# A change to a kernel

A Trainium2 kernel in raw Bass. Each change is traced through the code before it is run; then its result is given, and at the end why.

## The inputs

From the reference program:

~~~python
kernel_name = 'mk_seq_postln_d1_jaxref_r8_814f01'
~~~

The reference program's inputs, by name, type and shape:

~~~text
L0_attn_x: float32 [16, 512, 128]
L0_attn_Wq: float32 [128, 1024]
L0_attn_Wk: float32 [128, 1024]
L0_attn_Wv: float32 [128, 1024]
L0_attn_Wg: float32 [128, 1024]
L0_attn_Wo: float32 [1024, 128]
L0_ffn_lin0_w: float32 [128, 128]
L0_ffn_lin0_b: float32 [128]
L0_ffn_swi1_w1: float32 [128, 128]
L0_ffn_swi1_b1: float32 [128]
L0_ffn_swi1_w2: float32 [128, 128]
L0_ffn_swi1_b2: float32 [128]
L0_ffn_gate_w: float32 [8, 128]
L0_ffn_exp_w1: float32 [8, 128, 128]
L0_ffn_exp_w3: float32 [8, 128, 128]
L0_ffn_exp_w2: float32 [8, 128, 128]
L0_ffn_sh_w1: float32 [128, 256]
L0_ffn_sh_w3: float32 [128, 256]
L0_ffn_sh_w2: float32 [256, 128]
L0_ffn_lin1_w: float32 [128, 128]
L0_ffn_lin1_b: float32 [128]
L0_ffn_swi2_w1: float32 [128, 128]
L0_ffn_swi2_b1: float32 [128]
L0_ffn_swi2_w2: float32 [128, 128]
L0_ffn_swi2_b2: float32 [128]
~~~

## The kernel

This version passes the check below. Parts that the changes do not touch are left out, as marked.

~~~python
import concourse.bass as bass
from concourse import mybir
from contextlib import ExitStack
def gated_linear_attention_and_moe_block(
    nc: bass.Bass,
    x: bass.AP,
    Wq: bass.AP,
    Wk: bass.AP,
    Wv: bass.AP,
    Wg: bass.AP,
    Wo: bass.AP,
    lin0_w: bass.AP,
# ... lines 13 to 31 left out
):
# ... lines 33 to 35 left out
    i32 = mybir.dt.int32
    ALU = mybir.AluOpType
    ACT = mybir.ActivationFunctionType
    AX = mybir.AxisListType
    B, T, D = x.shape
    H = Wq.shape[1] // D
    C = 128
    NC = T // C
    HP = 2
    NP = H // HP
    G = HP * NC
    W = HP * T
    E, _, FH = exp_w1.shape
    NS = sh_w1.shape[1] // FH
    NE = E + NS
# ... lines 51 to 59 stand in the diff
            return ctx.enter_context(nc.sbuf_tensor(name, shape, dt))
        def sem(name):
            return ctx.enter_context(nc.semaphore(name))
        banks = [ctx.enter_context(nc.psum_tensor(f"bank{n}", [128, 512], fp32)) for n in range(8)]
        wq, wk, wg, wvo = ([sb(f"{n}_{part}", [128, H * D], f32r) for part in ("hi", "lo")]
                           for n in ("wq", "wk", "wg", "wvo"))
        ew1, ew3 = ([sb(f"{n}_{part}", [128, NE * FH], f32r) for part in ("hi", "lo")] for n in ("ew1", "ew3"))
        swf = [sb(f"swf_{part}", [128, 2 * 2 * D], f32r) for part in ("hi", "lo")]
        ew2 = [sb(f"ew2_{part}", [128, NE * D], f32r) for part in ("hi", "lo")]
        ew_raw = sb("ew_raw", [128, 3, NE * FH])
        ew1_raw, ew3_raw, ew2_raw = (ew_raw[:, i, :] for i in range(3))
        PARTS = 3
        spread = sb("spread", [PARTS * E, E, 128], bf16)
        eye_bf = sb("eye_bf", [128, 128], bf16)
        gate_rows = sb("gate_rows", [E, D])
        gate_t = sb("gate_t", [128, C])
        lin_b = sb("lin_b", [128, 2])
        swi_b = sb("swi_b", [128, 4])
        swf_b = sb("swf_b", [128, 4])
# ... lines 79 to 86 stand in the diff
        x_nat = sb("x_nat", [128, NC, D])
        xT = [sb(f"xT_{part}", [128, T], f32r) for part in ("hi", "lo")]
        qq_sb = [sb(f"qq_sb{i}", [128, 2, W]) for i in range(2)]
        q_sb = [t[:, 0, :] for t in qq_sb]
        qd_sb = [t[:, 1, :] for t in qq_sb]
        e_sb = sb("e_sb", [128, W // 2])
        k_sb = [sb(f"k_sb{i}", [128, W]) for i in range(2)]
# ... lines 94 to 99 stand in the diff
        sq_lo = sb("sq_lo", [128, 2 * HP, T], bf16)
        kt_sb = sb("kt_sb", [128, HP, NC - 1, 128])
        s_sb = sb("s_sb", [128, HP, NC - 1, D])
        ss_sb = sb("ss_sb", [128, 16])
        rn_sb = [sb(f"rn_sb{i}", [128, 2, HP, NC]) for i in range(2)]
        raw = {"wq": q_sb[0], "wk": q_sb[1], "wg": k_sb[0]}
        wv_raw = k_sb[1]
        wvT = a_sb[1]
        linT = tot_sb[1]
        wo = qd_sb[0][:, :].rearrange("p (h d) -> p h d", h=H)
        lin = qd_sb[1][:, 0:2 * D].rearrange("p (i d) -> p i d", i=2)
        swi = qd_sb[1][:, 2 * D:6 * D].rearrange("p (i n) -> p i n", i=2)
# ... lines 112 to 118 left out
        xt_sb = [[w[:, i * T:(i + 1) * T] for w in wg] for i in range(2)]
        r_sb = [w[:, 0:T] for w in wvo]
        xt32 = k_sb[1][:, 0:T]
# ... lines 122 to 124 left out
        comb_t = sb("comb_t", [PARTS * E, T], bf16)
# ... lines 126 to 128 left out
        gt, eq, eqe = (qd_sb[0][:, n * NC * E * E:(n + 1) * NC * E * E].rearrange("p (t j) -> p t j", j=E) for n in range(3))
# ... lines 130 to 133 left out
        gc_part = [[(wq, wk)[i // 2][part][:, i % 2 * T:(i % 2 + 1) * T] for i in range(4)] for part in range(2)]
        gc = [v_sb[i // 2][:, i % 2 * HP:(i % 2 + 1) * HP, :].rearrange("p c d -> p (c d)") for i in range(4)]
        sg = [sq_sb[:, i, :] for i in range(2)]
        gu = [t[:, :, :, :].rearrange("p h c d -> p (h c d)")[:, 0:T] for t in (kt_sb, s_sb)]
        s2, h_sb = (q_sb[0][:, i * T:(i + 1) * T] for i in range(2))
        s1 = q_sb[1][:, 0:T]
        o_sb = [k_sb[0][:, i * T:(i + 1) * T].rearrange("p (c d) -> p c d", c=NC) for i in range(2)]
        fold_ps = [banks[6], banks[7]]
        pj = [banks[0], banks[1]]
        sc = [banks[2], banks[3]]
# ... lines 144 to 159 left out
        const_dve = sem("const_dve")
# ... lines 161 to 178 left out
        rb_full = sem("rb_full")
        qn_done = sem("qn_done")
        q1_done = sem("q1_done")
        e_done = sem("e_done")
        k_up = sem("k_up")
        q_up = sem("q_up")
        tot_pool = sem("tot_pool")
        tot_done = sem("tot_done")
# ... lines 187 to 192 stand in the diff
        s_done = sem("s_done")
        av_done = sem("av_done")
        res_done = sem("res_done")
        ln_chain = sem("ln_chain")
        ve_done = sem("ve_done")
        rstd_done = sem("rstd_done")
        x1_done = sem("x1_done")
        out_done = [sem(f"out_done{i}") for i in range(2)]
# ... lines 201 to 235 left out
        def await_count(eng, s, count):
            if not (isinstance(count, int) and count <= 0):
                eng.wait_ge(s, count)
        def halves(ap, m):
            return ap.rearrange("p (n two m) -> p n two m", two=2, m=m)
# ... lines 241 to 245 left out
        def block_product(eng, ops, par, P, n):
# ... lines 247 to 249 left out
            else:
                before, count = (tot_pool, P * 2 + n) if n <= 2 else (tot_done, P * 5 + n - 2)
                eng.wait_ge(before, count)
            src = tot(par, m).rearrange("p (n two) -> p n two", two=2)
            ops.tensor_tensor(tot(par, 2 * m), src[:, :, 0], src[:, :, 1], ALU.mult).then_inc(tot_pool if n < 2 else tot_done, 1)
        def even_odd(ap):
            v = ap.rearrange("p (n k i) -> p n k i", k=2, i=2)
            return v[:, :, 0, :], v[:, :, 1, :]
# ... lines 258 to 265 stand in the diff
        @block.sync
        def _(sp):
            sp.dma_start(x_nat[:, :, :], x[0].rearrange("(c t) d -> t c d", t=C)).then_inc(xn_in, 16)
            for name, w in (("wq", Wq), ("wk", Wk), ("wg", Wg)):
                sp.dma_start(raw[name][:, :], w).then_inc(raw_in[name], 16)
            sp.dma_start(wv_raw[:, :], Wv).then_inc(w_in, 16)
            sp.dma_start(wo[:, :, :], Wo.rearrange("(h v) d -> v h d", v=D)).then_inc(w_in, 16)
            sp.dma_start(lin[:, 0, :], lin0_w).then_inc(w_in, 16)
# ... lines 274 to 283 left out
            sp.dma_start(x_all[:, :, :], x.rearrange("b (c t) d -> t (b c) d", t=C)).then_inc(x_in, 16)
            for dst, routed, shared in ((ew1_raw, exp_w1, sh_w1), (ew3_raw, exp_w3, sh_w3)):
                sp.dma_start(dst[:, 0:E * FH].rearrange("p (e f) -> p e f", e=E), routed.rearrange("e d f -> d e f")).then_inc(x_in, 16)
                sp.dma_start(dst[:, E * FH:NE * FH], shared).then_inc(x_in, 16)
# ... lines 288 to 290 left out
            def next_x(b):
                sp.wait_ge(xt_full, b)
                sp.dma_start(x_nat[:, :, :], x[bass.ds(b, 1)].rearrange("a (c t) d -> t (a c) d", t=C)).then_inc(xn_in, 16)
# ... lines 294 to 305 left out
            def store(n, par):
                sp.wait_ge(x1_done, B + n + 1)
                sp.dma_start(out[bass.ds(n, 1)].rearrange("a (c t) d -> t (a c) d", t=C), o_sb[par][:, :, :]).then_inc(out_done[par], 16)
# ... lines 309 to 319 left out
        def pool_setup(pool):
            nc.gpsimd.memset(ident[:, :], 0.0).then_inc(ident_done, 1)
            pool.wait_ge(ident_done, 1)
            nc.gpsimd.affine_select(out=ident[:, :], in_=ident[:, :], compare_op=ALU.not_equal, fill=1.0,
                                    base=0, pattern=[[-1, 128]], channel_multiplier=1).then_inc(ident_done, 1)
            nc.gpsimd.memset(ones[:, :], 1.0).then_inc(const_pool, 1)
            nc.gpsimd.memset(ones_wide[:, :], 1.0).then_inc(const_pool, 1)
            nc.gpsimd.memset(mask_half[:, :, :], 1.0).then_inc(const_pool, 1)
# ... lines 328 to 334 left out
            for i, m in enumerate((2, 4, 8, 16)):
                view = mask_half[:, i, :].rearrange("p (n m) -> p n m", m=m)
# ... lines 337 to 339 left out
                pool.wait_ge(const_pool, 12 + i)
                nc.gpsimd.affine_select(out=spread[:, :, :], in_=spread[:, :, :], compare_op=ALU.not_equal, fill=1.0,
                                        base=-i * E, pattern=[[-1, E], [0, 128]], channel_multiplier=1).then_inc(const_pool, 1)
            for i, m in enumerate((2, 4, 8, 16)):
                view = mask_half[:, i, :].rearrange("p (n m) -> p n m", m=m)
                nc.gpsimd.affine_select(out=view, in_=view, compare_op=ALU.is_ge, fill=0.0,
                                        base=m - 1, pattern=[[2 * m, 64 // m], [0, m]], channel_multiplier=-1).then_inc(const_pool, 1)
        CONST_POOL = 19
# ... lines 348 to 353 stand in the diff
                    pool.wait_ge(sq_full, P * 4 + n + 1)
                    pool.wait_ge(sq_top, P * 4 + n + 1)
                    nc.gpsimd.tensor_tensor(sq_lo[:, n, :], sq_sb[:, n % 2, :], sq_hi[:, n, :], ALU.subtract).then_inc(sq_done, 1)
                def inverse_norms(i):
                    pool.wait_ge(ss_evac, P * 2 + i + 1)
                    nc.gpsimd.tensor_tensor(rn_sb[par][:, i, :, :].rearrange("p h c -> p (h c)"), ss_sb[:, i * G:(i + 1) * G],
                                            expo[:, 0:G], ALU.pow).then_inc(rn_done, 1)
                for n in range(2 * HP - 1):
# ... lines 362 to 364 left out
                await_count(pool, q1_done, (P - 1) * 3)
# ... lines 366 to 401 left out
        def _(pe):
            def transposes_of_x(n):
                pe.wait_ge(xn_in, (n + 1) * 16)
                await_count(pe, qn_done, n * NP * HP - 1)
                for c in range(NC):
                    mm = nc.tensor.transpose(nb_ps[:, c * C:(c + 1) * C], x_nat[:, c, :], ident[:, :])
                mm.then_inc(xt_full, 1)
# ... lines 409 to 415 left out
            def project(p, P, w, n):
                bank = bank_of(P, n)
                col = (p * HP + n % HP) * D
                if n < HP:
                    three_passes(bank[:, :].rearrange("p (n k i) -> p n k i", k=2, i=2), lambda i: w[i][:, col:col + D],
                                 lambda i: xT[i][:, :].rearrange("p (n i k) -> p n k i", k=2, i=2)).then_inc(pj_full, 1)
                else:
                    three_passes(bank[:, :], lambda i: w[i][:, col:col + D], lambda i: xT[i][:, :]).then_inc(pj_full, 1)
            def project_values(p, P, n):
                bank = bank_of(P, 6 + n)
                for i in range(2):
                    c = 2 * n + i
                    mm = three_passes(bank[:, i * HP * D:(i + 1) * HP * D], lambda k: xT[k][:, c * C:(c + 1) * C],
                                      lambda k: wvo[k][:, p * HP * D:(p + 1) * HP * D])
                mm.then_inc(pj_full, 1)
            def sums_of_squares(P, i, n_x):
# ... lines 432 to 438 left out
                for h in range(HP):
                    for c in range(NC):
                        col = (h * NC + c) * SS
                        for part, sq in enumerate((sq_hi, sq_lo)):
                            mm = nc.tensor.matmul((nb_ps, su_ps)[i][:, col:col + SS], sq[:, i * HP + h, c * C:(c + 1) * C],
                                                  ones[:, :], start=part == 0, stop=part == 1)
                mm.then_inc(ss_full, 1)
            def spread_norms(par, P):
                pe.wait_ge(rn_done, P * 2 + 1)
                await_count(pe, s_done, (P - 1) * HP * (NC - 1))
                for h, bank in enumerate((nb_ps, kt_ps)):
                    for c in range(NC):
                        mm = nc.tensor.transpose(bank[:, c * C:(c + 1) * C],
# ... lines 452 to 491 stand in the diff
                    pe.wait_ge(k_up, (P + 1) * 6)
                    if not last:
                        pe.wait_ge(qn_done, (P + 2) * HP)
                else:
                    pe.wait_ge(kt_evac, P * HP + 1)
                for c in range(NC - 1):
                    lo = h * T + c * C
                    mm = nc.tensor.transpose(kt_ps[:, c * C:(c + 1) * C], k_sb[par][:, lo:lo + C], ident[:, :])
                mm.then_inc(kt_full, 1)
            def state_updates(par, P, h):
                pe.wait_ge(kt_evac, P * HP + h + 1)
                pe.wait_ge(pj_evac, (P + 1) * 8)
                if h == 0:
                    await_count(pe, s_done, P * HP * (NC - 1))
                    pe.wait_ge(ss_evac, 2 * (P + 1))
                for c in range(NC - 1):
                    mm = nc.tensor.matmul((su_ps, kt_ps)[h][:, c * D:(c + 1) * D], kt_sb[:, h, c, :],
                                          v_sb[par][:, c, h * D:(h + 1) * D], start=True, stop=True)
# ... lines 510 to 516 stand in the diff
                    await_count(pe, res_done, b)
                for c in range(NC):
                    nc.tensor.matmul(y_ps[:, c * D:(c + 1) * D], at_sb[par][:, h * NC + c, :], v_sb[par][:, c, h * D:(h + 1) * D],
                                     start=p == 0 and h == 0 and c == 0, stop=False, skip_group_check=True)
            def outputs_of_state(p, P, h):
                par = p % 2
                pe.wait_ge(s_done, (P + 1) * HP * (NC - 1))
                pe.wait_ge(q_up, (P + 1) * 6)
                for c in range(1, NC):
                    lo = h * T + c * C
                    mm = nc.tensor.matmul(y_ps[:, c * D:(c + 1) * D], qd_sb[par][:, lo:lo + C], s_sb[:, h, c - 1, :],
                                          start=False, stop=p == NP - 1 and h == HP - 1 and c == NC - 1, skip_group_check=True)
                mm.then_inc(av_done, 1)
# ... lines 530 to 541 left out
            for n in range(2):
                for i in range(4):
                    h = 4 * n + i
                    mm = nc.tensor.transpose(fold_ps[n][:, i * D:(i + 1) * D], wv_raw[:, h * D:(h + 1) * D], ident[:, :])
                mm.then_inc(fold_pe, 1)
            for i in range(2):
                nc.tensor.transpose(sc[0][:, i * D:(i + 1) * D], lin[:, i, :], ident[:, :])
            nc.tensor.transpose(sc[0][:, 2 * D:2 * D + E], gate_rows[:, :], ident[0:E, 0:E]).then_inc(fold_pe, 1)
            for i in range(2):
                for n in range(2):
                    mm = nc.tensor.matmul(sc[1][:, 2 * i + n:2 * i + n + 1], swi[:, i, n * D:(n + 1) * D],
                                          lin_b[:, i:i + 1], start=True, stop=True)
            mm.then_inc(fold_pe, 1)
            sums_of_squares(0, 0, 1)
            pe.wait_ge(fold_sb, 4)
            for n in range(2):
                for i in range(4):
                    h = 4 * n + i
                    mm = nc.tensor.matmul(fold_ps[n][:, i * D:(i + 1) * D],
                                          wvT[:, (n * 4 + i) * D:(n * 4 + i + 1) * D], wo[:, h, :], start=True, stop=True)
                mm.then_inc(fold_pe, 1)
            for i in range(2):
                mm = nc.tensor.matmul(sc[0][:, i * 2 * D:(i + 1) * 2 * D], linT[:, i * D:(i + 1) * D], swi[:, i, :],
                                      start=True, stop=True)
            mm.then_inc(fold_pe, 1)
# ... lines 567 to 570 left out
            for n in range(2):
                project_values(0, 0, n)
            scores(0, 0, 0)
            def body(b, first=False, last=False):
                for p, P, has_prev, has_next in slots(b, first, last):
                    par = p % 2
                    prev_p, next_p = (p - 1) % NP, (p + 1) % NP
                    n_x = b + 2 if p == NP - 1 else b + 1
# ... lines 579 to 585 stand in the diff
                        if p == NP - 1:
                            pe.wait_ge(xt_evac, n_x)
                            pe.wait_ge(x_lo, n_x)
                            project(next_p, P + 1, wq, 0)
                            transposes_of_k(1 - par, P - 1, 1)
                        project(next_p, P + 1, wq, 1)
                    if has_prev and not (has_next and p == NP - 1):
                        transposes_of_k(1 - par, P - 1, 1)
# ... lines 594 to 597 left out
                    scores(par, P, 3)
# ... lines 599 to 603 left out
                    scores(par, P, 4)
# ... lines 605 to 609 left out
                    scores(par, P, 5)
# ... lines 611 to 615 left out
                    scores(par, P, 6)
# ... lines 617 to 621 left out
                    scores(par, P, 7)
                    if has_next:
                        scores(1 - par, P + 1, 0)
# ... lines 625 to 637 left out
            def head_x(n):
                pe.wait_ge(nat_in, (n + 1) * 16)
                for c in range(NC):
                    mm = nc.tensor.transpose(h0_ps[:, c * C:(c + 1) * C], x_nat[:, c, :], ident[:, :])
                mm.then_inc(f_x1T, 1)
# ... lines 643 to 648 left out
            def head_gate(n, par):
                pe.wait_ge(v_xt32, n + 1)
                for c in range(NC):
                    mm = nc.tensor.matmul(h0_ps[:, c * C:(c + 1) * C], xt32[:, c * C:(c + 1) * C], gate_t[:, :],
                                          start=True, stop=True)
                mm.then_inc(f_gate, 1)
            def weights_t(n):
                pe.wait_ge(v_comb, n + 1)
                for c in range(NC):
                    mm = nc.tensor.matmul(h0_ps[0:PARTS * E, c * C:(c + 1) * C],
                                          comb_parts[:, c, :, :].rearrange("p i e -> p (i e)"), eye_bf[:, :], start=True, stop=True)
                mm.then_inc(f_ct, 1)
# ... lines 661 to 690 left out
            def tail_h(n):
                pe.wait_ge(v_h, n + 1)
                for c in range(NC):
                    mm = nc.tensor.transpose(h0_ps[:, c * C:(c + 1) * C], h_sb[:, c * C:(c + 1) * C], ident[:, :])
                mm.then_inc(f_hT, 1)
# ... lines 696 to 726 left out
                        if e == 6 and has_next:
                            if has_prev:
                                pe.wait_ge(res_done, B + n)
                            head_gate(n + 1, 1 - par)
            pe.wait_ge(res_done, B)
            head_x(0)
            head_z(0)
            head_gate(0, 0)
# ... lines 735 to 741 stand in the diff
            ffn(B - 2, last=True)
            for e in range(NE - LAG, NE):
                down(B - 1, 1, e)
            tail_z(B - 1)
            tail_h(B - 1)
        @block.scalar
        def _(act):
            def take_xT(n):
                act.wait_ge(xt_full, n + 1)
                await_count(act, pj_full, n * NP * 8)
                nc.scalar.activation(xT[0][:, :], nb_ps[:, :], ACT.Copy).then_inc(xt_evac, 1)
            def take_tile(par, P, n):
                act.wait_ge(pj_full, P * 8 + n + 1)
                if n == 0:
                    await_count(act, qk_full, (P - 1) * STEPS)
                if n == HP:
                    await_count(act, kt_full, (P - 1) * HP)
                dst = (q_sb, k_sb)[n // HP][par]
                nc.scalar.activation(dst[:, (n % HP) * T:(n % HP + 1) * T], pj[n % 2][:, :], ACT.Copy).then_inc(pj_evac, 1)
            def square(par, P, n):
# ... lines 762 to 764 left out
                src = (q_sb, k_sb)[n // HP][par][:, (n % HP) * T:(n % HP + 1) * T]
                nc.scalar.activation(sq_sb[:, n % 2, :], src, ACT.Square).then_inc(sq_full, 1)
                nc.scalar.activation(sq_hi[:, n, :], src, ACT.Square).then_inc(sq_top, 1)
            def take_gate(par, P):
                for h in range(HP):
                    act.wait_ge(pj_full, P * 8 + 5 + h)
                    if h == 0:
                        await_count(act, q1_done, (P - 1) * 3)
# ... lines 773 to 775 left out
                    nc.scalar.activation(a_sb[par][:, h * T:(h + 1) * T], pj[h][:, :], ACT.Sigmoid).then_inc(pj_evac, 1)
            def take_values(par, P, n):
                act.wait_ge(rn_done, (P + 1) * 2)
                await_count(act, av_done, (P - 1) * HP)
                act.wait_ge(pj_full, P * 8 + 7 + n)
                for i in range(2):
                    for h in range(HP):
                        c = 2 * n + i
                        at = (i * HP + h) * D
                        last = nc.scalar.activation(v_sb[par][:, c, h * D:(h + 1) * D], pj[n][:, at:at + D],
                                                    ACT.Copy, scale=rn_sb[par][:, 1, h, c:c + 1])
                last.then_inc(pj_evac, 1)
            def take_kT(P, h):
                act.wait_ge(kt_full, P * HP + h + 1)
                await_count(act, su_full, (P - 1) * HP + h + 1)
                nc.scalar.activation(kt_sb[:, h, :, :].rearrange("p c k -> p (c k)"), kt_ps[:, 0:(NC - 1) * C],
                                     ACT.Copy).then_inc(kt_evac, 1)
            def first_states(P):
                act.wait_ge(su_full, (P + 1) * HP)
# ... lines 795 to 809 stand in the diff
                act.wait_ge(raw_in[name], 16)
                nc.scalar.activation(w[0][:, :], raw[name][:, :], ACT.Copy).then_inc(w_hi, 1)
            act.wait_ge(w_lo, 3)
            for n in range(2 * HP):
                take_tile(0, 0, n)
                square(0, 0, n)
            act.wait_ge(w_in, W_ALL)
            for n in range(2):
                act.wait_ge(fold_pe, n + 1)
                nc.scalar.activation(wvT[:, n * 4 * D:(n + 1) * 4 * D], fold_ps[n][:, :], ACT.Copy).then_inc(fold_sb, 1)
            act.wait_ge(fold_pe, 3)
            nc.scalar.activation(linT[:, 0:2 * D], sc[0][:, 0:2 * D], ACT.Copy).then_inc(fold_sb, 1)
            nc.scalar.activation(gate_t[:, 0:E], sc[0][:, 2 * D:2 * D + E], ACT.Copy).then_inc(fold_sb, 1)
            for n in range(2):
                act.wait_ge(fold_pe, n + 5)
                nc.scalar.activation(wvo[0][:, n * 4 * D:(n + 1) * 4 * D], fold_ps[n][:, :], ACT.Copy).then_inc(w_hi, 1)
            act.wait_ge(fold_pe, 7)
            nc.scalar.activation(swf[0][:, :], sc[0][:, :], ACT.Copy).then_inc(w_hi, 1)
# ... lines 828 to 830 left out
            def high_experts(n):
                act.wait_ge(x_in, X_ALL)
                w, src = ((ew1, ew1_raw), (ew3, ew3_raw), (ew2, ew2_raw))[n]
                nc.scalar.activation(w[0][:, :], src, ACT.Copy).then_inc(e_hi, 1)
            def body(b, first=False, last=False):
                for p, P, has_prev, has_next in slots(b, first, last):
# ... lines 837 to 847 left out
                        take_kT(P - 1, 1)
                    if has_next:
                        square(1 - par, P + 1, 1)
                        take_tile(1 - par, P + 1, 2)
                        square(1 - par, P + 1, 2)
                    if has_prev:
                        first_states(P - 1)
                    if has_next:
# ... lines 856 to 861 stand in the diff
                        take_values(1 - par, P + 1, 1)
                    take_scores_64(par, P)
                    if p == NP - 2 and not last:
                        take_xT(b + 1)
                    if first and p < 3:
                        high_experts(p)
            body(0, first=True)
            with act.Fori(1, B - 1) as b:
# ... lines 870 to 874 left out
            def head_x(n):
                act.wait_ge(f_x1T, n + 1)
                await_count(act, f_z, n)
                nc.scalar.activation(x1T[0][:, :], h0_ps[:, :], ACT.Copy).then_inc(a_x1T, 1)
# ... lines 879 to 882 left out
            def head_xt(n, par):
                act.wait_ge(v_xt32, n + 1)
                await_count(act, f_u, (n - 1) * NE)
                nc.scalar.activation(xt_sb[par][0][:, :], xt32, ACT.Copy).then_inc(a_xt, 1)
# ... lines 887 to 895 left out
            def high_gc(n, par, e):
# ... lines 897 to 899 left out
                nc.scalar.activation(gc_part[0][(par * NE + e) % 4], gc[(par * NE + e) % 4], ACT.Copy).then_inc(a_gc, 1)
            def take_weights_t(n):
                act.wait_ge(f_ct, n + 1)
                nc.scalar.activation(comb_t[:, :], h0_ps[0:PARTS * E, :], ACT.Copy).then_inc(a_ct, 1)
            def take_r(n):
                act.wait_ge(f_down, (n + 1) * NE)
                await_count(act, f_zo, n)
                nc.scalar.activation(r_sb[0][:, :], r_ps[:, :], ACT.Copy).then_inc(a_r, 1)
# ... lines 908 to 936 left out
            act.wait_ge(av_done, B * NP * HP)
# ... lines 938 to 950 left out
        def _(dve):
            def normalise_q(par, P, h):
                dve.wait_ge(rb_full, P * HP + h + 1)
                seg = q_sb[par][:, h * T:(h + 1) * T]
# ... lines 955 to 958 left out
            def own_products(par, P):
                dve.wait_ge(qn_done, (P + 1) * HP)
                await_count(dve, qk_full, (P - 1) * STEPS + 1)
                nc.vector.tensor_tensor(e_sb[:, :].rearrange("p (n i) -> p n i", i=2), even_odd(q_sb[par])[0],
                                        pairs_of(k_sb[par][:, :])[0], ALU.mult).then_inc(e_done, 1)
            def first_growth(par, P):
                dve.wait_ge(tot_pool, P * 2 + 1)
                grow(par, 1, "k").then_inc(q1_done, 1)
                await_count(dve, av_done, (P - 1) * HP)
                for odd in range(2):
                    by = pairs_of(a_sb[par][:, :])[0] if odd == 0 else \
                        tot(par, 2).rearrange("p (n i) -> p n i", i=2)
                    nc.vector.tensor_tensor(pairs_of(qd_sb[par])[odd], even_odd(q_sb[par])[odd], by, ALU.mult).then_inc(q1_done, 1)
            def grow(par, m, which):
                side = 1 if which == "q" else 0
                buf = (qd_sb if which == "q" else k_sb)[par]
                view = halves(buf[:, :], m)[:, :, side, :]
                by = tot(par, m).rearrange("p (n two) -> p n two", two=2)[:, :, 1 - side:2 - side]
                if 2 * m == C:
                    lo = 1 if which == "q" else 0
                    view = view.rearrange("p (h c) m -> p h c m", h=HP)[:, :, lo:lo + NC - 1, :]
                    by = by.rearrange("p (h c) o -> p h c o", h=HP)[:, :, lo:lo + NC - 1, :]
                    by = by.to_broadcast([128, HP, NC - 1, m])
# ... lines 982 to 1006 stand in the diff
                await_count(dve, av_done, P * HP)
                n = P * HP * (NC - 1)
                for c in range(1, NC - 1):
                    for h in range(HP):
                        dve.wait_ge(s_done, n + (HP if c == 1 else HP * (c - 1) + h + 1))
                        whole = tot(par, C)[:, h * NC + c:h * NC + c + 1]
                        nc.vector.scalar_tensor_tensor(out=s_sb[:, h, c, :], in0=s_sb[:, h, c - 1, :], scalar=whole,
                                                       in1=(su_ps, kt_ps)[h][:, c * D:(c + 1) * D],
                                                       op0=ALU.mult, op1=ALU.add).then_inc(s_done, 1)
            def clamp_sums(P, i):
                dve.wait_ge(ss_full, P * 2 + i + 1)
                await_count(dve, rn_done, (P - 1) * 2 + i + 1)
                nc.vector.tensor_scalar(ss_sb[:, i * G:(i + 1) * G], (nb_ps, su_ps)[i][:, 0:G * SS:SS], L2_EPS * L2_EPS, None,
                                        ALU.max).then_inc(ss_evac, 1)
            def ln_halves(n, y, resid):
                await_count(dve, x1_done, n)
                nc.vector.tensor_tensor(res[:, :, :], y, resid, ALU.add).then_inc(res_done, 1)
# ... lines 1024 to 1026 left out
            def ln_variance(n):
                step = n * (NC + 6) + NC
                dve.wait_ge(ln_chain, step)
                nc.vector.tensor_tensor(lt[:, 0, :], stats[:, :, 1], stats[:, :, 4], ALU.add).then_inc(ln_chain, 1)
                nc.vector.tensor_tensor(lt[:, 1, :], stats[:, :, 1], stats[:, :, 4], ALU.subtract).then_inc(ln_chain, 1)
                nc.vector.tensor_tensor(lt[:, 2, :], stats[:, :, 2], stats[:, :, 5], ALU.add).then_inc(ln_chain, 1)
# ... lines 1033 to 1036 left out
                nc.vector.tensor_scalar(lt[:, 4, :], lt[:, 2, :], 1.0 / D, LN_EPS, ALU.mult, ALU.add).then_inc(ln_chain, 1)
                dve.wait_ge(ln_chain, step + 6)
                await_count(dve, rstd_done, n)
                nc.vector.tensor_tensor(ve[:, :], lt[:, 3, :], lt[:, 4, :], ALU.add).then_inc(ve_done, 1)
            def ln_apply(n, dst):
                dve.wait_ge(rstd_done, n + 1)
                for c in range(NC):
                    last = nc.vector.tensor_scalar(dst(c), res[:, c, :], mean[:, c:c + 1], rstd[:, c:c + 1],
                                                   ALU.subtract, ALU.mult)
                last.then_inc(x1_done, 1)
            y3 = y_ps[:, :].rearrange("p (c d) -> p c d", c=NC)
            def x_rows(b):
                return x_all[:, bass.ds(b * NC, NC), :]
            def ln1_apply(b):
                ln_apply(b, lambda c: x_all[:, bass.ds(b * NC + c, 1), :].rearrange("p o d -> p (o d)"))
            low_xT(0)
            for n, (w, name) in enumerate(((wq, "wq"), (wk, "wk"), (wg, "wg"))):
                dve.wait_ge(w_hi, n + 1)
# ... lines 1055 to 1062 stand in the diff
            for n in range(2):
                dve.wait_ge(w_hi, n + 4)
                cols = slice(n * 4 * D, (n + 1) * 4 * D)
                nc.vector.tensor_tensor(wvo[1][:, cols], fold_ps[n][:, :], wvo[0][:, cols].bitcast(fp32), ALU.subtract).then_inc(w_lo, 1)
# ... lines 1067 to 1078 stand in the diff
                w, src = ((ew1, ew1_raw), (ew3, ew3_raw), (ew2, ew2_raw))[n]
                nc.vector.tensor_tensor(w[1][:, :], src, w[0][:, :].bitcast(fp32), ALU.subtract).then_inc(e_lo, 1)
            def body(b, first=False, last=False):
# ... lines 1082 to 1095 stand in the diff
                                normalise_q(1 - par, P + 1, h)
                        if j == 3:
# ... lines 1098 to 1110 stand in the diff
                            clamp_sums(P + 1, 0)
                        if j == 4 and has_prev:
                            states(1 - par, P - 1)
                        if j == 3 and p == 1 and not first:
                            dve.wait_ge(av_done, b * NP * HP)
                            ln_halves(b - 1, y3, x_rows(b - 1))
                        if j == 3 and first and p > 0:
                            low_experts(p - 1)
                        if j == 5 and p == 1 and not first:
                            ln_variance(b - 1)
                        if j == 3 and p == 2 and not first:
                            ln1_apply(b - 1)
                        if j == 5 and has_next:
                            clamp_sums(P + 1, 1)
                    if has_next:
# ... lines 1126 to 1136 stand in the diff
            body(0, first=True)
            with dve.Fori(1, B - 1) as b:
                body(b)
            body(B - 1, last=True)
            P = B * NP - 1
            states(P % 2, P)
            dve.wait_ge(av_done, B * NP * HP)
            ln_halves(B - 1, y3, x_rows(B - 1))
# ... lines 1145 to 1149 left out
            def head_z(n):
# ... lines 1151 to 1153 left out
                nc.vector.scalar_tensor_tensor(out=xt32, in0=h1_ps[:, :], scalar=swf_b[:, 1:2], in1=s1,
                                               op0=ALU.add, op1=ALU.mult).then_inc(v_xt32, 1)
# ... lines 1156 to 1164 left out
            def logits(n):
                dve.wait_ge(f_gate, n + 1)
                g3 = h0_ps[:, :].rearrange("p (c e) -> p c e", c=NC)[:, :, 0:E]
                nc.vector.tensor_reduce(lmax[:, :], g3, axis=AX.X, op=ALU.max).then_inc(v_top, 1)
                dve.wait_ge(v_top, n * TOP + 1)
                await_count(dve, a_ex, n)
                nc.vector.tensor_tensor(lg[:, :, :], g3, lmax[:, :].rearrange("p (c o) -> p c o", o=1).to_broadcast([128, NC, E]),
                                        ALU.subtract).then_inc(v_lg, 1)
            def rank_experts(n):
                four = lambda t: t[:, :, :].rearrange("p (c e) j -> p c e j", e=E)
                of_j = ex[:, :, :].rearrange("p c (o j) -> p c o j", o=1).to_broadcast([128, NC, E, E])
                of_e = ex[:, :, :].rearrange("p c (e o) -> p c e o", o=1).to_broadcast([128, NC, E, E])
                first_of = earlier[:, :, :].rearrange("p (o e) j -> p o e j", o=1).to_broadcast([128, NC, E, E])
# ... lines 1178 to 1184 left out
                nc.vector.tensor_tensor(four(gt), four(gt), four(eqe), ALU.add).then_inc(v_top, 1)
                dve.wait_ge(v_top, top + 5)
                nc.vector.tensor_reduce(rank[:, :, :], four(gt), axis=AX.X, op=ALU.add).then_inc(v_top, 1)
            def choose(n):
# ... lines 1189 to 1193 left out
                nc.vector.tensor_reduce(den[:, :], picked[:, :, :], axis=AX.X, op=ALU.add).then_inc(v_top, 1)
# ... lines 1195 to 1197 left out
                nc.vector.tensor_tensor(comb[:, :, :], picked[:, :, :],
                                        rden[:, :].rearrange("p (c o) -> p c o", o=1).to_broadcast([128, NC, E]),
# ... lines 1200 to 1222 left out
            def tail_z(n):
                dve.wait_ge(a_s2, n + 1)
                await_count(dve, f_hT, n)
                nc.vector.scalar_tensor_tensor(out=h_sb, in0=h1_ps[:, :], scalar=swf_b[:, 3:4], in1=s2,
                                               op0=ALU.add, op1=ALU.mult).then_inc(v_h, 1)
# ... lines 1228 to 1296 left out
~~~

## The check

Each version is built for the chip and then run in the instruction-level simulator with its race detector on. The run must end, and the outputs must be finite and agree with the reference within bounds. A version can fail by a data race, a semaphore race, a deadlock, NaN or inf, wrong values, a read of memory that it has not written, or a refusal by the build. The simulator fills memory that was never written with NaN and refuses most reads of bytes that still belong to an earlier tile. The race detector takes semaphore waits and drains, with what follows from them, as order. Queue order serves between TensorE's matmuls and transposes, except in the row-tile case below; on another engine it does not order a compute instruction's write after an earlier compute instruction's read, whatever the distance. It also counts as data races, when nothing orders them, two engines on one PSUM bank and 32-partition quadrant, reads included; two matmuls from different row tiles of one tiling mode into one bank and quadrant; and two Pool instructions in which different Q7 cores both read or both write the same 16 partitions, the cores being counted from each operand's start partition. A wait on an engine's compute instruction covers its earlier compute instructions. Most reads of SBUF or PSUM bytes last written under another tensor's name are refused, padding included.

## Change 1, to the kernel above

~~~diff
--- before.py
+++ after.py
@@ -51,9 +51,13 @@
     TOPK = 4
     LN_EPS = 1e-5
     L2_EPS = 1e-12
-    STEPS = 8
+    STEPS = 7
+    EVACS = 6
     SS = 32
-    HALF = {j: 2 ** (j - 1) for j in range(2, STEPS)}
+    SB = 32
+    NB = C // SB
+    HB = SB // 2
+    HALF = {j: 2 ** (j - 1) for j in range(2, 8)}
     ctx = ExitStack()
     with ctx:
         def sb(name, shape, dt=fp32):
@@ -79,8 +83,10 @@
         ident = sb("ident", [128, 128])
         ones = sb("ones", [128, SS], bf16)
         ones_wide = sb("ones_wide", [128, 128])
-        mask_odd = sb("mask_odd", [128, 64])
+        mask_even = sb("mask_even", [128, HB])
+        mask_odd = sb("mask_odd", [128, HB])
         mask_half = sb("mask_half", [128, 4, 64])
+        mask_sub = sb("mask_sub", [128, 4, HB])
         earlier = sb("earlier", [128, E, E])
         expo = sb("expo", [128, 16])
         x_all = sb("x_all", [128, B * NC, D])
@@ -94,6 +100,7 @@
         a_sb = [sb(f"a_sb{i}", [128, W]) for i in range(2)]
         tot_sb = [sb(f"tot_sb{i}", [128, W]) for i in range(2)]
         at_sb = [sb(f"at_sb{i}", [128, G, C]) for i in range(2)]
+        diag_sb = sb("diag_sb", [128, G, SB])
         v_sb = [sb(f"v_sb{i}", [128, NC, HP * D]) for i in range(2)]
         sq_sb = sb("sq_sb", [128, 2, T])
         sq_hi = sb("sq_hi", [128, 2 * HP, T], bf16)
@@ -187,6 +194,8 @@
         qk_full = sem("qk_full")
         sc_evac = sem("sc_evac")
         sc_act = sem("sc_act")
+        at_zero = sem("at_zero")
+        at_diag = sem("at_diag")
         kt_full = sem("kt_full")
         kt_evac = sem("kt_evac")
         su_full = sem("su_full")
@@ -258,8 +267,10 @@
         def pairs_of(ap):
             v = ap.rearrange("p (n i k) -> p n i k", k=2, i=2)
             return v[:, :, :, 0], v[:, :, :, 1]
-        def bank_of_step(j):
-            return sc[(j + 1) % 2]
+        def columns(j):
+            bank, lo, n = {0: (1, 0, G * HB), 1: (0, 0, G * SB), 3: (0, G * SB, G * HB), 4: (1, G * HB, G * HB),
+                           5: (0, G * (SB + HB), G * HB), 6: (1, G * SB, G * SB), 7: (0, 0, G * 2 * SB)}[j]
+            return sc[bank][:, lo:lo + n]
         def slots(b, first, last):
             for p in range(NP):
                 yield p, b * NP + p, not (first and p == 0), not (last and p == NP - 1)
@@ -348,6 +359,8 @@
         @block.gpsimd
         def _(pool):
             pool_setup(pool)
+            for i in range(2):
+                nc.gpsimd.memset(at_sb[i][:, :, :], 0.0).then_inc(at_zero, 1)
             def norms(par, P):
                 await_count(pool, ss_full, P * 2)
                 def low_square(n):
@@ -452,40 +465,41 @@
                                                  rn_sb[par][:, 0, h, c:c + 1].to_broadcast([128, 128]), ident[:, :])
                     mm.then_inc(rb_full, 1)
             def scores(par, P, j):
-                bank = bank_of_step(j)
+                out = columns(j)
                 if j == 0:
-                    await_count(pe, sc_act, P * 3 - 1)
                     pe.wait_ge(e_done, P + 1)
-                    nc.tensor.matmul(bank[:, :], ones_wide[:, :], e_sb[:, :], start=True, stop=True).then_inc(qk_full, 1)
-                    return
-                if j < 3:
-                    if j == 1:
-                        await_count(pe, sc_act, P * 3)
-                    else:
-                        pe.wait_ge(sc_evac, P * 8 + 1)
-                    pe.wait_ge(q1_done, 3 * (P + 1))
-                    for c in range(NC):
-                        lo = (j - 1) * T + c * C
-                        moving = qq_sb[par][:, :, lo:lo + C].rearrange("p w (n two m) -> p w n two m", two=2, m=2)[:, :, :, 1, :]
-                        mm = nc.tensor.matmul(bank[:, c * C:(c + 1) * C].rearrange("p (w n m) -> p w n m", w=2, m=2),
-                                              k_sb[par][:, lo:lo + C], moving, start=True, stop=True)
+                    for n in range(NB):
+                        moving = e_sb[:, :].rearrange("p (g n t) -> p g n t", n=NB, t=HB)[:, :, n, :]
+                        mm = nc.tensor.matmul(out[n * SB:(n + 1) * SB, :].rearrange("p (g t) -> p g t", t=HB),
+                                              ones_wide[:, 0:SB], moving, start=True, stop=True)
                     mm.then_inc(qk_full, 1)
                     return
-                pe.wait_ge(sc_evac, P * 8 + j + 1)
+                if j == 1:
+                    await_count(pe, sc_act, P * 3)
+                    pe.wait_ge(q1_done, 3 * (P + 1))
+                    for g in range(G):
+                        for n in range(NB):
+                            lo = g * C + n * SB
+                            moving = qq_sb[par][:, :, lo:lo + SB].rearrange("p w (n two m) -> p w n two m", two=2, m=2)[:, :, :, 1, :]
+                            mm = nc.tensor.matmul(out[n * SB:(n + 1) * SB, g * SB:(g + 1) * SB].rearrange("p (w n m) -> p w n m", w=2, m=2),
+                                                  k_sb[par][:, lo:lo + SB], moving, start=True, stop=True)
+                    mm.then_inc(qk_full, 1)
+                    return
                 pe.wait_ge(k_up, P * 6 + j - 2)
                 pe.wait_ge(q_up, P * 6 + j - 2)
+                if j == 7:
+                    pe.wait_ge(sc_evac, (P + 1) * EVACS)
+                m = HALF[j]
                 for g in range(G):
-                    lo = g * C
-                    if j < 6:
-                        mm = nc.tensor.matmul(bank[:, g * 64:(g + 1) * 64], k_sb[par][:, lo:lo + C],
-                                              halves(qd_sb[par][:, lo:lo + C], HALF[j])[:, :, 1, :], start=True, stop=True)
-                        continue
-                    m = HALF[j]
-                    for n in range(64 // m):
-                        left = lo + 2 * m * n
-                        mm = nc.tensor.matmul(bank[2 * m * n:2 * m * n + m, g * 64 + m * n:g * 64 + m * (n + 1)],
-                                              k_sb[par][:, left:left + m], qd_sb[par][:, left + m:left + 2 * m],
-                                              start=True, stop=True)
+                    for n in range(NB if j < 6 else C // (2 * m)):
+                        left = g * C + (n * SB if j < 6 else 2 * m * n)
+                        if j < 6:
+                            mm = nc.tensor.matmul(out[n * SB:(n + 1) * SB, g * HB:(g + 1) * HB], k_sb[par][:, left:left + SB],
+                                                  halves(qd_sb[par][:, left:left + SB], m)[:, :, 1, :], start=True, stop=True)
+                        else:
+                            mm = nc.tensor.matmul(out[2 * m * n:2 * m * n + m, g * m:(g + 1) * m],
+                                                  k_sb[par][:, left:left + m], qd_sb[par][:, left + m:left + 2 * m],
+                                                  start=True, stop=True)
                 mm.then_inc(qk_full, 1)
             def transposes_of_k(par, P, h, last=False):
                 if h == 0:
@@ -510,7 +524,7 @@
                 mm.then_inc(su_full, 1)
             def outputs_of_chunk(p, P, b, h):
                 par = p % 2
-                pe.wait_ge(sc_evac, (P + 1) * 8)
+                pe.wait_ge(at_diag, (P + 1) * NB)
                 pe.wait_ge(sc_act, (P + 1) * 3)
                 pe.wait_ge(pj_evac, (P + 1) * 8)
                 if p == 0 and h == 0:
@@ -579,7 +593,6 @@
                     if has_next and p < NP - 1:
                         project(next_p, P + 1, wq, 0)
                     scores(par, P, 1)
-                    scores(par, P, 2)
                     if has_prev:
                         transposes_of_k(1 - par, P - 1, 0)
                     if has_next:
@@ -735,7 +748,7 @@
             pe.wait_ge(s_done, B * NP * HP * (NC - 1))
             pe.wait_ge(kt_evac, B * NP * HP)
             pe.wait_ge(e_lo, 3)
-            pe.wait_ge(const_dve, 2)
+            pe.wait_ge(const_dve, 5)
             ffn(0, first=True)
             with pe.Fori(1, B // 2 - 1) as i:
                 ffn(2 * i)
@@ -795,15 +808,22 @@
                 await_count(act, av_done, P * HP)
                 for h in range(HP):
                     nc.scalar.activation(s_sb[:, h, 0, :], (su_ps, kt_ps)[h][:, 0:D], ACT.Copy).then_inc(s_done, 1)
+            def spread_diagonal(par, P):
+                act.wait_ge(sc_evac, (P + 1) * EVACS)
+                if isinstance(P, int) and P == 0:
+                    act.wait_ge(at_zero, 2)
+                await_count(act, av_done, (P - 1) * HP)
+                for n in range(NB):
+                    rows = slice(n * SB, (n + 1) * SB)
+                    nc.scalar.activation(at_sb[par][rows, :, rows], diag_sb[rows, :, :], ACT.Copy).then_inc(at_diag, 1)
             def take_scores_32(par, P):
+                act.wait_ge(qk_full, P * STEPS + 6)
+                s = columns(6).rearrange("p (g t) -> p g t", t=SB)
+                nc.scalar.activation(at_sb[par][0:32, :, 32:64], s[0:32, :, :], ACT.Copy).then_inc(sc_act, 1)
+                nc.scalar.activation(at_sb[par][64:96, :, 96:128], s[64:96, :, :], ACT.Copy).then_inc(sc_act, 1)
+            def take_scores_64(par, P):
                 act.wait_ge(qk_full, P * STEPS + 7)
-                act.wait_ge(sc_evac, (P + 1) * 8)
-                s = bank_of_step(6)[:, :].rearrange("p (g t) -> p g t", t=64)
-                nc.scalar.activation(at_sb[par][0:32, :, 32:64], s[0:32, :, 0:32], ACT.Copy).then_inc(sc_act, 1)
-                nc.scalar.activation(at_sb[par][64:96, :, 96:128], s[64:96, :, 32:64], ACT.Copy).then_inc(sc_act, 1)
-            def take_scores_64(par, P):
-                act.wait_ge(qk_full, P * STEPS + 8)
-                s = bank_of_step(7)[:, :].rearrange("p (g t) -> p g t", t=64)
+                s = columns(7).rearrange("p (g t) -> p g t", t=64)
                 nc.scalar.activation(at_sb[par][0:64, :, 64:128], s[0:64, :, :], ACT.Copy).then_inc(sc_act, 1)
             take_xT(0)
             for w, name in ((wq, "wq"), (wk, "wk"), (wg, "wg")):
@@ -856,6 +876,7 @@
                         take_tile(1 - par, P + 1, 3)
                         square(1 - par, P + 1, 3)
                         take_gate(1 - par, P + 1)
+                    spread_diagonal(par, P)
                     take_scores_32(par, P)
                     if has_next:
                         take_values(1 - par, P + 1, 0)
@@ -982,25 +1003,23 @@
                 elif m > 1:
                     by = by.to_broadcast([128, W // (2 * m), m])
                 return nc.vector.tensor_tensor(view, view, by, ALU.mult)
-            def keep_masked(dst, s, mask, groups):
-                nc.vector.tensor_tensor(dst, s, mask.rearrange("p (o t) -> p o t", o=1).to_broadcast([128, groups, 64]),
+            def keep_masked(dst, s, mask):
+                nc.vector.tensor_tensor(dst, s, mask.rearrange("p (o t) -> p o t", o=1).to_broadcast([128, G, HB]),
                                         ALU.mult).then_inc(sc_evac, 1)
-            def keep_level(par, j, first_group, groups, s):
+            def keep_level(j, s):
                 m = HALF[j]
-                dst = at_sb[par][:, first_group:first_group + groups, :]\
-                    .rearrange("p g (n two m) -> p g n two m", two=2, m=m)[:, :, :, 1, :]
-                mask = mask_half[:, j - 2, :].rearrange("p (o n m) -> p o n m", o=1, m=m)\
-                    .to_broadcast([128, groups, 64 // m, m]).bitcast(i32)
+                dst = diag_sb[:, :, :].rearrange("p g (n two m) -> p g n two m", two=2, m=m)[:, :, :, 1, :]
+                mask = mask_sub[:, j - 2, :].rearrange("p (o n m) -> p o n m", o=1, m=m)\
+                    .to_broadcast([128, G, HB // m, m]).bitcast(i32)
                 nc.vector.copy_predicated(dst, mask, s.rearrange("p g (n m) -> p g n m", m=m)).then_inc(sc_evac, 1)
-            def take_own(par, P):
-                await_count(dve, av_done, (P - 1) * HP)
+            def take_own(P):
+                await_count(dve, at_diag, P * NB)
                 dve.wait_ge(qk_full, P * STEPS + 1)
-                s = bank_of_step(0)[:, :].rearrange("p (g t) -> p g t", t=64)
-                keep_masked(at_sb[par][:, :, 0::2], s, ident[:, 0::2], G)
-            def merged(h):
-                return bank_of_step(1 + h)[:, :].rearrange("p (c w t) -> p c w t", w=2, t=64)
-            def take_level(par, j):
-                keep_level(par, j, 0, G, bank_of_step(j)[:, :].rearrange("p (g t) -> p g t", t=64))
+                keep_masked(diag_sb[:, :, 0::2], columns(0).rearrange("p (g t) -> p g t", t=HB), mask_even[:, :])
+            def merged():
+                return columns(1).rearrange("p (g w t) -> p g w t", w=2, t=HB)
+            def take_level(j):
+                keep_level(j, columns(j).rearrange("p (g t) -> p g t", t=HB))
             def states(par, P):
                 dve.wait_ge(su_full, (P + 1) * HP)
                 dve.wait_ge(tot_done, (P + 1) * 5)
@@ -1055,8 +1074,14 @@
                 nc.vector.tensor_tensor(w[1][:, :], raw[name][:, :], w[0][:, :].bitcast(fp32), ALU.subtract).then_inc(w_lo, 1)
             dve.wait_ge(const_pool, CONST_POOL)
             dve.wait_ge(ident_done, 2)
-            nc.vector.tensor_tensor(mask_odd[:, :], ident[:, 0::2], ident[:, 1::2], ALU.add).then_inc(const_dve, 1)
             nc.vector.tensor_copy(eye_bf[:, :], ident[:, :]).then_inc(const_dve, 1)
+            by_place = ident[:, :].rearrange("p (n t two) -> p two t n", n=NB, two=2)
+            nc.vector.tensor_reduce(mask_even[:, :], by_place[:, 0, :, :], axis=AX.X, op=ALU.add).then_inc(const_dve, 1)
+            nc.vector.tensor_reduce(mask_odd[:, :], by_place[:, 1, :, :], axis=AX.X, op=ALU.add).then_inc(const_dve, 1)
+            nc.vector.tensor_reduce(mask_sub[:, :, :], mask_half[:, :, :].rearrange("p i (n t) -> p i t n", n=NB),
+                                    axis=AX.X, op=ALU.add).then_inc(const_dve, 1)
+            dve.wait_ge(const_dve, 4)
+            nc.vector.tensor_tensor(mask_odd[:, :], mask_odd[:, :], mask_even[:, :], ALU.add).then_inc(const_dve, 1)
             dve.wait_ge(fold_pe, 4)
             nc.vector.tensor_tensor(swf_b[:, :], swi_b[:, :], sc[1][:, 0:4], ALU.add).then_inc(fold_bias, 1)
             clamp_sums(0, 0)
@@ -1067,12 +1092,12 @@
             dve.wait_ge(w_hi, 6)
             nc.vector.tensor_tensor(swf[1][:, :], sc[0][:, :], swf[0][:, :].bitcast(fp32), ALU.subtract).then_inc(w_lo, 1)
             clamp_sums(0, 1)
-            dve.wait_ge(const_dve, 1)
+            dve.wait_ge(const_dve, 5)
             for h in range(HP):
                 normalise_q(0, 0, h)
             own_products(0, 0)
             first_growth(0, 0)
-            take_own(0, 0)
+            take_own(0)
             def low_experts(n):
                 dve.wait_ge(x_in, X_ALL)
                 dve.wait_ge(e_hi, n + 1)
@@ -1082,14 +1107,12 @@
                 for p, P, has_prev, has_next in slots(b, first, last):
                     par = p % 2
                     qk = P * STEPS
-                    for h in range(HP):
-                        dve.wait_ge(qk_full, qk + 2 + h)
-                        keep_masked(at_sb[par][:, h * NC:(h + 1) * NC, 1::2], merged(h)[:, :, 0, :], mask_odd[:, :], NC)
-                    dve.wait_ge(sc_evac, P * 8 + 3)
+                    dve.wait_ge(qk_full, qk + 2)
+                    keep_masked(diag_sb[:, :, 1::2], merged()[:, :, 0, :], mask_odd[:, :])
                     grow(par, 2, "q").then_inc(q_up, 1)
                     grow(par, 2, "k").then_inc(k_up, 1)
-                    for h in range(HP):
-                        keep_level(par, 2, h * NC, NC, merged(h)[:, :, 1, :])
+                    dve.wait_ge(sc_evac, P * EVACS + 2)
+                    keep_level(2, merged()[:, :, 1, :])
                     for j in range(3, 7):
                         if j == 6 and has_next:
                             for h in range(HP):
@@ -1098,13 +1121,13 @@
                             dve.wait_ge(tot_pool, P * 2 + 2)
                         else:
                             dve.wait_ge(tot_done, P * 5 + j - 3)
-                        dve.wait_ge(qk_full, qk + j + 1)
+                        dve.wait_ge(qk_full, qk + j)
                         if j < 6:
-                            dve.wait_ge(sc_evac, P * 8 + j + 2)
+                            dve.wait_ge(sc_evac, P * EVACS + j)
                         grow(par, HALF[j], "q").then_inc(q_up, 1)
                         grow(par, HALF[j], "k").then_inc(k_up, 1)
                         if j < 6:
-                            take_level(par, j)
+                            take_level(j)
                             for n in range(j - 1, j if j < 5 else 7):
                                 block_product(dve, nc.vector, par, P, n)
                         if j == 3 and has_next:
@@ -1126,11 +1149,11 @@
                         own_products(1 - par, P + 1)
                     if has_next:
                         first_growth(1 - par, P + 1)
-                    dve.wait_ge(qk_full, qk + 8)
+                    dve.wait_ge(qk_full, qk + 7)
                     dve.wait_ge(tot_done, P * 5 + 4)
                     grow(par, HALF[7], "k").then_inc(k_up, 1)
                     if has_next:
-                        take_own(1 - par, P + 1)
+                        take_own(P + 1)
                     grow(par, HALF[7], "q").then_inc(q_up, 1)
                     if p == NP - 2 and not last:
                         low_xT(b + 1)
~~~

### Trace

**Step 1. The hunks.** Sizes: the old `e_sb` matmul filled a 512-column bank, so W = 1024, T = 512, NC = 4, G = 8; SB = 32, NB = 4, HB = 16.
- Constants: STEPS 8→7, EVACS = 6; HALF keeps keys 2..7.
- New `mask_even`, `mask_sub`; `mask_odd` shrinks to 16 columns.
- New `diag_sb` [128, 8, 32].
- New semaphores `at_zero`, `at_diag`.
- `columns(j)` replaces `bank_of_step`: column ranges in `sc[0]`, `sc[1]`.
- Pool zeroes both `at_sb`.
- `scores`: 32-wide blocks, step 2 removed, the `sc_evac` wait kept only for j = 7, the `sc_act` wait of j = 0 removed.
- `outputs_of_chunk` waits on `at_diag`.
- The call `scores(par, P, 2)` is dropped.
- PE waits `const_dve` 5.
- ACT gains `spread_diagonal`; `take_scores_32/64` get new counts and columns.
- ACT body calls `spread_diagonal`.
- DVE evacuations write `diag_sb`.
- DVE builds the masks by `tensor_reduce`.
- DVE waits `const_dve` 5; `take_own(0)`.
- DVE body, three hunks: new `qk_full` and `sc_evac` counts.

**Step 2. Layout and operands.**
- `sc[0]`: j1 0:256, j3 256:384, j5 384:512, j7 0:512.
- `sc[1]`: j0 0:128, j4 128:256, j6 256:512.

All ranges lie inside one bank. The new matmuls write partitions 0, 32, 64, 96 with 32 stationary columns and all 128 contraction rows. The Trainium skill, "TensorE: Matmul & The Clock Gate", allows column tiles at these four starts. All share one row tile, so the row-tile rule is not touched. For j = 1 the output is 2·8·2 = 32 columns and the moving operand is w = 2, n = 8, m = 2, which matches. For j = 3..5 both have 16 columns. Each DVE evacuation has one PSUM input. SBUF grows by 1024 + 256 + 64 − 192 = 1152 bytes; several tiles are left out, so no total can be formed.

**Step 3. Counts.** `qk_full` per slot: j0→1, j1→2, j3→3, j4→4, j5→5, j6→6, j7→7, which equals STEPS. The waits `qk + 2`, `qk + j`, `qk + 7`, `P*STEPS + 6` and `+ 7` name the right steps.

`sc_evac` per slot: own 1, masked odd 2, level 2 →3, level 3 →4, level 4 →5, level 5 →6, which equals EVACS. The wait `P*EVACS + j` at j = 3, 4, 5 names the preceding write of `diag_sb`.

`k_up` and `q_up`: grow m=2 →1, j3 →2, j4 →3, j5 →4, j6 →5, j7 →6, unchanged.

`const_dve`: eye, three reduces and one add give 5. The wait for 4 covers both inputs of the add.

**Step 4. First writes under the new names.** `mask_even`, `mask_odd` and `mask_sub` are written before `dve.wait_ge(const_dve, 5)`, which precedes `take_own(0)`. `diag_sb[:, :, 0::2]` and `[:, :, 1::2]` together cover the tile before `spread_diagonal` reads it behind `sc_evac >= 6`. `take_own(P+1)` rewrites it behind `at_diag >= (P+1)*4`, so the ACT reads are finished. The lower blocks of `at_sb` come from the Pool memsets, and `act.wait_ge(at_zero, 2)` at P = 0 covers both buffers. Steps 0, 1, 3, 4, 5 write all four quadrants, so the 128-partition reads find written PSUM. No unwritten read appears.

**Step 5. Mask values.** `by_place[:, 0]` summed over n gives 1 where p mod 32 = 2t. The odd mask becomes 1 where t = (p mod 32)//2. `mask_sub` folds four 16-column groups, and for m ≤ 16 a row's ones fall in a single group, so the values stay 0 or 1. The folding is consistent with the 32-wide blocks.

**Step 6. With the `sc_evac` wait gone, is each PE write ordered after the last read of its bank?**
- j = 4 (`sc[1]`): waits `k_up >= P*6+2`; the last reader, `take_own(P)`, is earlier on DVE and covered.
- j = 5 (`sc[0]`): waits `P*6+3`, from the grows of j = 4, which follow `take_level(3)`.
- j = 6 (`sc[1]`): waits `P*6+4`, which follows `take_level(4)`.
- j = 7 (`sc[0]`): `pe.wait_ge(sc_evac, (P + 1) * EVACS)` covers level 5.
- j = 1 (`sc[0]`): `await_count(pe, sc_act, P * 3)` covers `take_scores_64(P-1)`.
- j = 3 (`sc[0]`): needs its own step.

**Step 7. Step 3 against level 2.** DVE order at P = 0:
1. `keep_masked(... merged()[:, :, 0, :] ...)`, `sc_evac` = 2.
2. `grow(par, 2, "q")`, `q_up` = 1.
3. `grow(par, 2, "k")`, `k_up` = 1.
4. `keep_level(2, merged()[:, :, 1, :])`, which reads `sc[0]` within 0:256 on all 128 partitions, `sc_evac` = 3.

`scores(0, 0, 3)` waits only `k_up >= 1` and `q_up >= 1`. Both can be met before item 4 starts. It then writes `sc[0][n*32:(n+1)*32, 256:384]` in all four quadrants.

In the old version `pe.wait_ge(sc_evac, P * 8 + j + 1)` = 4 named exactly the level-2 read of `sc[0]`. That line is removed.

Can another path supply the order? Lines 594 to 597 are left out. After item 4, however, DVE only waits (`tot_pool`, then `qk_full >= 3`, which is step 3 itself), so the single increment that could carry the order is `sc_evac` = 3. The printed waits on `sc_evac` outside DVE are PE at j = 7 and `spread_diagonal`, both for 6, and both need step 3 done first.

Do disjoint columns help? The Trainium skill, "PSUM — Partial Sum Buffer", states that two engines on one bank and quadrant collide even at different columns, and the check counts this as a data race. The pair repeats at P = 5 (`k_up >= 31`, `sc_evac` 33 never awaited by PE) and at the last slot. The TensorE write and the VectorE read of `sc[0]` are unordered in every slot.

**Step 8. Step 0 of the next slot.** `scores(1 - par, P + 1, 0)` writes `sc[1]` 0:128 behind `e_done` alone, while `take_scores_32(P)` reads `sc[1]` 256:512 on quadrants 0 and 2. The removed wait `sc_act >= P*3 - 1` ordered these. The PE lines 599 to 621 are partly left out, so an indirect order cannot be excluded. This is a possible second conflict, later than the one in step 7.

**Step 9. Cycles.** `spread_diagonal` waits `sc_evac` at the place where `take_scores_32` did before. `take_own(P+1)` needs `at_diag`, which needs only DVE's level 5 of slot P and `av_done` of slot P−2. `outputs_of_chunk` waits (P+1)·4, and four copies increment per slot. Every wait is reachable.

**Step 10. Weighing.** The printed lines show no illegal operand. The output start at partition 96 and the unknown SBUF total leave some room for a build refusal. Counts, masks and first writes hold. The certain fault is that of step 7, met in slot 0 on any schedule, because nothing orders `scores(0, 0, 3)` after `keep_level(2)`. The conflict of step 8 ranks behind it. The forecast is a PSUM bank data race on `sc[0]`.

Verdict before the run: it fails with a data race (chance of passing: 3 in 100).

### Result

The version failed with a data race.

~~~text
PsumBankConflict: PSUM bank conflict (core 0): PE WRITE(bank2) and the earlier DVE READ(bank2) both use PSUM bank 2, partitions 0-31, and nothing orders them: the earlier instruction is DVE instruction #26 and engine PE is only synchronized with DVE instructions through #25.
Prior Instruction I-7527 : DVE CopyPredicated wait:S[sc_evac]>=2 out=[dt.float32@diag_sb_set+2:[[256, 128], [4, 64], [1, 2]]] in=[dt.int32@mask_sub_set:[[64, 128], [0, 8], [1, 16]], dt.float32@bank2_set+16:[[512, 128], [32, 8], [1, 16]]]  update:S[sc_evac]++1
Current Instruction I-938 :  PE Matmult wait:S[q_up]>=1 out=[dt.float32@bank2_set+256:[[512, 32], [1, 16]]] in=[dt.float32@qq_sb0_set+1028:[[2048, 128], [8, 4], [1, 4]], dt.float32@k_sb0_set:[[1024, 128], [1, 32]]] start_tensor_calc=True stop_tensor_calc=True tile_size=(128, 32) tile_position=(0, 0) 
~~~

## Trying a fix

Step 7 found this. I-938 is `scores(0, 0, 3)`, writing bank2 (`sc[0]`) from column 256 behind `q_up` 1; I-7527 is level 2, DVE instruction #26, one past the #25 that PE has seen. The bank reuse named in step 8 gets its removed wait back too.

~~~diff
--- before.py
+++ after.py
@@ -468,4 +468,5 @@
                 out = columns(j)
                 if j == 0:
+                    await_count(pe, sc_act, P * 3 - 1)
                     pe.wait_ge(e_done, P + 1)
                     for n in range(NB):
@@ -488,4 +489,6 @@
                 pe.wait_ge(k_up, P * 6 + j - 2)
                 pe.wait_ge(q_up, P * 6 + j - 2)
+                if j == 3:
+                    pe.wait_ge(sc_evac, P * EVACS + 3)
                 if j == 7:
                     pe.wait_ge(sc_evac, (P + 1) * EVACS)
~~~

Count `P * EVACS + 3` is level 2's increment, which needs only step 1, so it orders step 3 without a cycle. Count `P * 3 - 1` covers both copies of `take_scores_32` in the slot before, and stood at the same place in the passing version. Steps 4 to 7 stay ordered through `k_up` and `sc_evac`. What remains is a second fault in left-out lines or in the first values through `diag_sb`; a pass is likely. Chance of passing: 83 in 100.

The patched version passed the check.

The pass confirms that with the two waits the reported conflict is gone and that they bring neither a deadlock nor a second fault; the patched version was not run on a chip. In slot 0 the `sc_act` count is -1, for which `await_count` emits no wait, so the `sc_evac` wait alone orders the reported pair. The phrase that level 2's increment "needs only step 1" was too narrow: on the DVE queue it also follows `take_own(P)` with its waits, for `P >= 1` the one on `at_diag`. The pass shows that no cycle comes of it. The patch cures the fault and keeps the 32-wide layout. It gives up the overlap of step 3 with level 2 and, unless left-out lines already ruled it out, that of the next slot's step 0 with `take_scores_32`. No run had the `sc_evac` wait without the one on `sc_act`, so the need for the latter is not proven.

## Why change 1 failed

The Trainium skill, "PSUM — Partial Sum Buffer", gives the rule that decides the case: two engines on one bank and 32-partition quadrant need an order, even at disjoint columns. The original kernel gave it with `pe.wait_ge(sc_evac, P * 8 + j + 1)`, which the change removed.

A chip could be harmed too: by that page, such accesses raise `PSUM_COLLISION` when they overlap in time, and the reader mostly gets wrong data (not run).

The trace in hindsight. Step 7 decided it, and its counts hold.

Step 9 has one false phrase: `at_diag` "needs only DVE's level 5 of slot P and `av_done` of slot P−2". At P = 0 `spread_diagonal` also waits for `at_zero` ≥ 2. From slot 1 on its copies also follow `first_states(P - 1)` on the ACT queue, with its wait for `su_full`. The conclusion that every wait is reachable is borne out by the patched version's pass.

Steps 7 and 8 rested partly on left-out PE lines. The message settles step 7 for slot 0: there those lines gave no order. For the later slots the claim rests on the printed lines, since the run stopped in slot 0. The build accepted the SBUF total and the outputs at partition 96, doubted in step 10. The conflict of step 8 was never reported: the failing version stopped at the earlier one, and the patched version restores `await_count(pe, sc_act, P * 3 - 1)`, so whether left-out lines already ordered it stays open.

To carry over. When a change packs several matmul outputs into column ranges of one PSUM bank and drops evacuation waits, check for each matmul that a remaining wait, its own or an earlier one on its engine, orders it directly or through a chain after the last read or write of that bank and quadrant by another engine. Disjoint columns give no protection.
